# Rework of the attention loop's schedule: one step per head pair, filler work paced by a new budget, and a reordered tail

A Trainium2 kernel in Tile, reviewed for correctness before it was run.

## The reference

~~~python
import numpy as np
import jax
import jax.numpy as jnp
def _softmax(x, axis=-1):
    return jax.nn.softmax(x, axis=axis)
def _gelu(x):
    return jax.nn.gelu(x, approximate=True)
def _silu(x):
    return jax.nn.silu(x)
def _sigmoid(x):
    return jax.nn.sigmoid(x)
def _layernorm(x, axis=-1, eps=1e-5):
    m = jnp.mean(x, axis=axis, keepdims=True)
    v = jnp.var(x, axis=axis, keepdims=True)
    return (x - m) / jnp.sqrt(v + eps)
def _scatter_add(tgt, idx, src, axis=0):
    return tgt.at[idx].add(src)
def _segment_sum(src, seg, n):
    return jax.ops.segment_sum(src, seg, n)
kernel_name = 'mk_adj_resnorm_d2_adj_512_b98d68'
def setup_inputs(seed: int = 0):
    np.random.seed(seed)
    _w = jnp.asarray
    def _rec_inputs():
        import jax
        import jax.numpy as jnp
        _gk = jax.random.key(seed)
        x = -0.0002928 + 1 * jax.random.normal(jax.random.fold_in(_gk, 1), (32, 512, 512), jnp.float32)
        _a = jax.random.bernoulli(jax.random.fold_in(_gk, 2), 0.0625, (512, 512))
        _a = jnp.logical_or(_a, jnp.swapaxes(_a, -1, -2))
        _a = jnp.logical_or(_a, jnp.eye(512, dtype=bool))
        _af = _a.astype(jnp.float32)
        adj = _af
        return x, adj
    x, adj = _rec_inputs()
    def _L0_gnn_setup():
        import jax, jax.numpy as jnp
        import numpy as np
        B, N, D = (4, 2048, 512)
        H, HD = (8, 64)
        key = jax.random.key(seed)
        ks = jax.random.split(key, 6)
        x = jax.random.normal(ks[0], (B, N, D), dtype=jnp.float32)
        adj = (jax.random.uniform(ks[1], (N, N)) < 0.1).astype(jnp.float32)
        adj = jnp.maximum(adj, jnp.eye(N, dtype=jnp.float32))
        s = 0.02
        Wq = jax.random.normal(ks[2], (D, H * HD), dtype=jnp.float32) * s
        Wk = jax.random.normal(ks[3], (D, H * HD), dtype=jnp.float32) * s
        Wv = jax.random.normal(ks[4], (D, H * HD), dtype=jnp.float32) * s
        bq = jnp.zeros((H * HD,), dtype=jnp.float32)
        bk = jnp.zeros((H * HD,), dtype=jnp.float32)
        bv = jnp.zeros((H * HD,), dtype=jnp.float32)
        return {'x': x, 'adj': adj, 'Wq': Wq, 'bq': bq, 'Wk': Wk, 'bk': bk, 'Wv': Wv, 'bv': bv}
    _L0_gnn_all = _L0_gnn_setup()
    _L0_gnn_in = {k: v for k, v in _L0_gnn_all.items() if k in ('Wq', 'bq', 'Wk', 'bk', 'Wv', 'bv', )}
    del _L0_gnn_all
    def _L1_gnn_setup():
        import jax, jax.numpy as jnp
        import numpy as np
        B, N, D, O = (8, 4096, 512, 512)
        key = jax.random.key(seed)
        k1, k2, k3, k4 = jax.random.split(key, 4)
        x = jax.random.normal(k1, (B, N, D), dtype=jnp.float32)
        adj = jax.random.uniform(k2, (N, N), dtype=jnp.float32)
        weight = jax.random.normal(k3, (D, O), dtype=jnp.float32) * 0.02
        bias = jax.random.normal(k4, (O,), dtype=jnp.float32) * 0.02
        return {'x': x, 'adj': adj, 'weight': weight, 'bias': bias}
    _L1_gnn_all = _L1_gnn_setup()
    _L1_gnn_in = {k: v for k, v in _L1_gnn_all.items() if k in ('weight', 'bias', )}
    del _L1_gnn_all
    return {
        "x": x,
        "adj": adj,
        "L0_gnn_Wq": _L0_gnn_in["Wq"],
        "L0_gnn_bq": _L0_gnn_in["bq"],
        "L0_gnn_Wk": _L0_gnn_in["Wk"],
        "L0_gnn_bk": _L0_gnn_in["bk"],
        "L0_gnn_Wv": _L0_gnn_in["Wv"],
        "L0_gnn_bv": _L0_gnn_in["bv"],
        "L1_gnn_weight": _L1_gnn_in["weight"],
        "L1_gnn_bias": _L1_gnn_in["bias"],
    }
def reference(x, adj, L0_gnn_Wq, L0_gnn_bq, L0_gnn_Wk, L0_gnn_bk, L0_gnn_Wv, L0_gnn_bv, L1_gnn_weight, L1_gnn_bias):
    import jax
    import jax.numpy as jnp
    def _L0_gnn_ref(x, adj, Wq, bq, Wk, bk, Wv, bv):
        import jax, jax.numpy as jnp
        import numpy as np
        B, N, D = (4, 2048, 512)
        H, HD = (8, 64)
        b, n, _ = x.shape
        q = (x @ Wq + bq).reshape(b, n, H, HD)
        k = (x @ Wk + bk).reshape(b, n, H, HD)
        v = (x @ Wv + bv).reshape(b, n, H, HD)
        scores = jnp.einsum('bihd,bjhd->bhij', q, k) / jnp.sqrt(jnp.float32(HD))
        mask = jnp.where(adj == 0, jnp.float32(-1000000000.0), jnp.float32(0.0))
        scores = scores + mask[None, None, :, :]
        weights = jax.nn.softmax(scores, axis=-1)
        out = jnp.einsum('bhij,bjhd->bihd', weights, v)
        return out.reshape(b, n, H * HD)
    def _L1_gnn_ref(x, adj, weight, bias):
        import jax, jax.numpy as jnp
        import numpy as np
        B, N, D, O = (8, 4096, 512, 512)
        y = jnp.einsum('nm,bmd->bnd', adj, x)
        out = jnp.einsum('bnd,do->bno', y, weight) + bias
        return out
    x = _layernorm(x + _L0_gnn_ref(x, adj, L0_gnn_Wq, L0_gnn_bq, L0_gnn_Wk, L0_gnn_bk, L0_gnn_Wv, L0_gnn_bv), axis=-1)
    x = _layernorm(x + _L1_gnn_ref(x, adj, L1_gnn_weight, L1_gnn_bias), axis=-1)
    return x
~~~

## The kernel before

This version passed the check below.

~~~python
from contextlib import ExitStack
import concourse.bass as bass
import concourse.tile as tile
from concourse import mybir
from concourse.masks import make_identity
from concourse._compat import with_exitstack
FP = mybir.dt.float32
FR = mybir.dt.float32r
I32 = mybir.dt.int32
U8 = mybir.dt.uint8
AF = mybir.ActivationFunctionType
ALU = mybir.AluOpType
AX = mybir.AxisListType
EPS = 1e-5
NEG = -1.0e9
P = 128
HD = 64
GROUP = 4
BOUND = 1.0e20
def load_row(nc, pool, v, name):
    t = pool.tile([P, v.shape[0]], FP, name=name)
    nc.sync.dma_start(t, bass.AP(tensor=v.tensor, offset=v.offset, ap=[[0, P], [1, v.shape[0]]]))
    return t
def load_col(nc, pool, v, name):
    t = pool.tile([P, v.shape[0] // P], FP, name=name)
    nc.sync.dma_start(t, v.rearrange("(c p) -> p c", p=P))
    return t
def load_weight(pool, w, name, queue):
    t = pool.tile([P, w.shape[0] // P, w.shape[1]], FP, name=name)
    queue.dma_start(t, w.rearrange("(c p) f -> p c f", p=P))
    return t
@with_exitstack
def general_kernel(ctx: ExitStack, tc, x, adj, Wq, bq, Wk, bk, Wv, bv, W1, b1, out):
    nc = tc.nc
    B, N, D = x.shape
    H = Wq.shape[1] // HD
    NB, DB = N // P, D // P
    root = float(HD) ** 0.5
    consts = ctx.enter_context(tc.tile_pool(name="g_consts", bufs=1))
    work = ctx.enter_context(tc.tile_pool(name="g_work", bufs=1))
    psum = ctx.enter_context(tc.tile_pool(name="g_psum", bufs=1, space=bass.MemoryType.PSUM))
    ident = consts.tile([P, P], FP, name="g_ident")
    make_identity(nc, ident)
    eps = consts.tile([P, 1], FP, name="g_eps")
    nc.gpsimd.memset(eps, EPS)
    wq = load_weight(consts, Wq, "g_wq", nc.scalar)
    wk = load_weight(consts, Wk, "g_wk", nc.sync)
    wv = load_weight(consts, Wv, "g_wv", nc.scalar)
    w1 = load_weight(consts, W1, "g_w1", nc.scalar)
    bq_c = load_col(nc, consts, bq, "g_bq")
    bk_c = load_col(nc, consts, bk, "g_bk")
    bv_r = load_row(nc, consts, bv, "g_bv")
    b1_r = load_row(nc, consts, b1, "g_b1")
    adj_s = consts.tile([P, NB, N], FP, name="g_adj")
    nc.sync.dma_start(adj_s, adj.rearrange("(c p) m -> p c m", p=P))
    mask = consts.tile([P, NB, N], FP, name="g_mask")
    nc.vector.tensor_scalar(mask, adj_s, 0.0, NEG * root, op0=ALU.is_equal, op1=ALU.mult)
    def transpose(dst, src):
        for c in range(NB):
            pt = psum.tile([P, NB, P], FP, name="g_pt")
            for m in range(NB):
                nc.tensor.transpose(pt[:, m, :], src[:, c, m * P:(m + 1) * P], ident)
            nc.vector.tensor_copy(dst[:, :, c * P:(c + 1) * P], pt)
    def product(dst, left, right, bias=None, col=None):
        for r in range(NB):
            pm = psum.tile([P, N], FP, name="g_pm")
            for d in range(DB):
                nc.tensor.matmul(pm, left[:, d, r * P:(r + 1) * P], right[:, d, :],
                                 start=(d == 0), stop=(d == DB - 1))
            if bias is not None:
                nc.vector.tensor_add(dst[:, r, :], pm, bias)
            elif col is not None:
                nc.vector.tensor_scalar(dst[:, r, :], pm, col[:, r:r + 1], None, op0=ALU.add)
            else:
                nc.vector.tensor_copy(dst[:, r, :], pm)
    def norm(rows):
        stat = work.tile([P, NB, 2], FP, name="g_stat")
        for c in range(NB):
            st = work.tile([P, nc.vector.BN_STATS_DIM], FP, name="g_bnst")
            nc.vector.bn_stats(st, rows[:, c, :])
            nc.vector.bn_aggr(stat[:, c, :], st)
        rstd = work.tile([P, NB], FP, name="g_rstd")
        nc.scalar.activation(rstd, stat[:, :, 1], AF.Sqrt, bias=eps)
        nc.vector.reciprocal(rstd, rstd)
        for c in range(NB):
            nc.vector.tensor_scalar(rows[:, c, :], rows[:, c, :], stat[:, c, 0:1], rstd[:, c:c + 1],
                                    op0=ALU.subtract, op1=ALU.mult)
    adjT = consts.tile([P, NB, N], FP, name="g_adjT")
    transpose(adjT, adj_s)
    with tc.For_i(0, B, 1) as b:
        rows = work.tile([P, NB, D], FP, name="g_x")
        nc.sync.dma_start(rows, x[bass.ds(b, 1)].rearrange("o (c p) d -> p (o c) d", p=P))
        flip = work.tile([P, NB, N], FP, name="g_flip")
        transpose(flip, rows)
        q = work.tile([P, NB, N], FP, name="g_q")
        k = work.tile([P, NB, N], FP, name="g_k")
        v = work.tile([P, NB, D], FP, name="g_v")
        product(q, wq, flip, col=bq_c)
        product(k, wk, flip, col=bk_c)
        product(v, flip, wv, bias=bv_r)
        for c in range(NB):
            for h in range(H):
                lanes, hp = slice((h % 2) * HD, (h % 2 + 1) * HD), h // 2
                ps = psum.tile([P, N], FP, name="g_ps")
                nc.tensor.matmul(ps, q[lanes, hp, c * P:(c + 1) * P], k[lanes, hp, :], start=True, stop=True)
                neg = work.tile([P, N], FP, name="g_neg")
                nmax = work.tile([P, 1], FP, name="g_nmax")
                total = work.tile([P, 1], FP, name="g_sum")
                nc.vector.tensor_tensor_reduce(neg, ps, mask[:, c, :], scale=-1.0 / root, scalar=3.0e38,
                                               op0=ALU.add, op1=ALU.min, accum_out=nmax)
                e = work.tile([P, 1, N], FP, name="g_e")
                nc.scalar.activation(e[:, 0, :], neg, AF.Exp, bias=nmax, scale=-1.0, accum_out=total)
                pt = psum.tile([P, NB, P], FP, name="g_pt")
                for j in range(NB):
                    nc.tensor.transpose(pt[:, j, :], e[:, 0, j * P:(j + 1) * P], ident)
                et = work.tile([P, NB, P], FP, name="g_et")
                nc.vector.tensor_copy(et, pt)
                po = psum.tile([P, HD], FP, name="g_po")
                for j in range(NB):
                    nc.tensor.matmul(po, et[:, j, :], v[:, j, h * HD:(h + 1) * HD],
                                     start=(j == 0), stop=(j == NB - 1))
                nc.vector.reciprocal(total, total)
                att = work.tile([P, HD], FP, name="g_att")
                nc.vector.tensor_scalar(att, po, total, None, op0=ALU.mult)
                row = rows[:, c, h * HD:(h + 1) * HD]
                nc.vector.tensor_add(row, row, att)
        norm(rows)
        y = work.tile([P, NB, N], FP, name="g_flip")
        product(y, rows, adjT)
        for c in range(NB):
            nc.vector.tensor_add(rows[:, c, :], rows[:, c, :], b1_r)
        z = work.tile([P, NB, D], FP, name="g_v")
        product(z, y, w1)
        nc.vector.tensor_add(rows, rows, z)
        norm(rows)
        nc.sync.dma_start(out[bass.ds(b, 1)].rearrange("o (c p) d -> p (o c) d", p=P), rows)
def gnn_resnorm_kernel(tc, *args):
    nc = tc.nc
    with tc.tile_pool(name="verdict", bufs=1) as keep:
        verdict = keep.tile([1, 1], I32, name="verdict")
        fast_kernel(tc, verdict, *args)
        amiss = nc.values_load(verdict[0:1, 0:1], min_val=0, max_val=1,
                               skip_runtime_bounds_check_because="it is a comparison's result, 0 or 1")
        with tc.If(amiss > 0):
            general_kernel(tc, *args)
@with_exitstack
def fast_kernel(ctx: ExitStack, tc, verdict, x, adj, Wq, bq, Wk, bk, Wv, bv, W1, b1, out):
    nc = tc.nc
    B, N, D = x.shape
    H = Wq.shape[1] // HD
    HP = H // 2
    NB = N // P
    DB = D // P
    assert N == 512 and D == 512 and H * HD == D
    root = float(HD) ** 0.5
    consts = ctx.enter_context(tc.tile_pool(name="consts", bufs=1))
    work = ctx.enter_context(tc.tile_pool(name="work", bufs=2))
    psum = ctx.enter_context(tc.tile_pool(name="psum", bufs=1, space=bass.MemoryType.PSUM))
    ctx.enter_context(tc.manual_schedule())
    def bank(*shape):
        return psum.tile([P, *shape], FP, name="bank", tag="bank", bufs=3)
    X = {}
    def load(b, by_block=False):
        X[b] = work.tile([P, NB, D], FP, name="xs", bufs=4)
        if by_block:
            for c in range(NB):
                nc.sync.dma_start(X[b][:, c, :], x[b, c * P:(c + 1) * P, :])
        else:
            nc.sync.dma_start(X[b], x[b].rearrange("(c p) d -> p c d", p=P))
    load(0, by_block=True)
    wq = load_weight(consts, Wq, "wq", nc.sync)
    wk = load_weight(consts, Wk, "wk", nc.sync)
    bq_c = load_col(nc, consts, bq, "bq_c")
    bk_c = load_col(nc, consts, bk, "bk_c")
    adj_s = work.tile([P, NB, N], FP, name="yT", bufs=1)
    nc.sync.dma_start(adj_s, adj.rearrange("(c p) m -> p c m", p=P))
    wv = load_weight(consts, Wv, "wv", nc.sync)
    bv_r = load_row(nc, consts, bv, "bv_r")
    for b in range(1, min(3, B)):
        load(b)
    w1 = load_weight(consts, W1, "w1", nc.sync)
    b1_r = load_row(nc, consts, b1, "b1_r")
    ident = consts.tile([P, P], FP, name="ident")
    make_identity(nc, ident)
    ones = consts.tile([P, P // GROUP], FP, name="ones")
    nc.gpsimd.memset(ones, 1.0)
    eps = consts.tile([P, 1], FP, name="eps")
    nc.gpsimd.memset(eps, EPS)
    sums = consts.tile([P, B * (H // GROUP)], FP, name="sums")
    inverses = consts.tile([P, NB, GROUP], FP, name="inverses")
    nc.gpsimd.memset(inverses, 0.0)
    adjT = consts.tile([P, NB, N], FR, name="adjT")
    inexact = consts.tile([P, NB], FP, name="inexact")
    edge = consts.tile([P, NB, N], U8, name="edge")
    def adjacency(c):
        pt = bank(NB, P)
        for m in range(NB):
            nc.tensor.transpose(pt[:, m, :], adj_s[:, c, m * P:(m + 1) * P], ident)
        block = adjT[:, :, c * P:(c + 1) * P]
        nc.vector.tensor_copy(block, pt)
        cut = work.tile([P, NB, P], FP, name="attT", bufs=3)
        nc.vector.tensor_tensor(cut, pt, block.bitcast(FP), op=ALU.not_equal)
        nc.vector.tensor_reduce(inexact[:, c:c + 1], cut, axis=AX.XY, op=ALU.add)
        nc.vector.tensor_scalar(edge[:, :, c * P:(c + 1) * P], pt, 0.0, None, op0=ALU.not_equal)
    XT, QT, KT, V = {}, {}, {}, {}
    def x_transpose(b, c):
        if c == 0:
            XT[b] = work.tile([P, DB, N], FP, name="xT", bufs=1)
        pt = bank(DB, P)
        for d in range(DB):
            nc.tensor.transpose(pt[:, d, :], X[b][:, c, d * P:(d + 1) * P], ident)
        nc.scalar.activation(XT[b][:, :, c * P:(c + 1) * P], pt, AF.Copy)
    def project_qk(b, hp, which):
        w, bias, store, name = (wq, bq_c, QT, "qT") if which == 0 else (wk, bk_c, KT, "kT")
        if hp == 0:
            store[b] = work.tile([P, HP, N], FP, name=name)
        pm = bank(N)
        for d in range(DB):
            nc.tensor.matmul(pm, w[:, d, hp * P:(hp + 1) * P], XT[b][:, d, :],
                             start=(d == 0), stop=(d == DB - 1))
        if which == 0:
            nc.scalar.activation(store[b][:, hp, :], pm, AF.Identity, bias=bias[:, hp:hp + 1])
        else:
            nc.vector.tensor_scalar(store[b][:, hp, :], pm, bias[:, hp:hp + 1], None, op0=ALU.add)
    def project_v(b, c):
        if c == 0:
            V[b] = work.tile([P, NB, D], FP, name="v")
        pm = bank(D)
        for d in range(DB):
            nc.tensor.matmul(pm, XT[b][:, d, c * P:(c + 1) * P], wv[:, d, :],
                             start=(d == 0), stop=(d == DB - 1))
        nc.vector.tensor_add(V[b][:, c, :], pm, bv_r)
    def flips(b):
        return [(x_transpose, b, c) for c in range(NB)] if b < B else []
    def projections(b):
        if b >= B:
            return []
        units = [(project_qk, b, hp, w) for hp in range(HP) for w in range(2)]
        return units + [(project_v, b, c) for c in range(NB)]
    STAT, HIGH, LOW = {}, {}, {}
    def statistics(b, which, c):
        if b + which not in STAT:
            STAT[b + which] = work.tile([P, 2 * NB, 2], FP, name="stat", bufs=3)
        st = work.tile([P, nc.vector.BN_STATS_DIM], FP, name="bnst")
        nc.vector.bn_stats(st, X[b][:, c, :])
        nc.vector.bn_aggr(STAT[b + which][:, which * NB + c, :], st)
    def normalise(t, slots):
        lo, hi = slots[0], slots[-1] + 1
        rstd = work.tile([P, 2 * NB], FP, name="rstd")
        nc.scalar.activation(rstd[:, lo:hi], STAT[t][:, lo:hi, 1], AF.Sqrt, bias=eps)
        nc.vector.reciprocal(rstd[:, lo:hi], rstd[:, lo:hi])
        for slot in slots:
            row = X[t - slot // NB][:, slot % NB, :]
            nc.vector.tensor_scalar(row, row, STAT[t][:, slot, 0:1], rstd[:, slot:slot + 1],
                                    op0=ALU.subtract, op1=ALU.mult)
    def split(b):
        high = HIGH[b] = work.tile([P, NB, D], FR, name="high", bufs=1)
        low = LOW[b] = work.tile([P, NB, D], FR, name="low", bufs=1)
        nc.scalar.activation(high, X[b], AF.Copy)
        nc.vector.tensor_sub(low, X[b], high.bitcast(FP))
    def store(b, blocks=None):
        for c in blocks or ():
            nc.sync.dma_start(out[b, c * P:(c + 1) * P, :], X[b][:, c, :])
        if blocks is None:
            nc.sync.dma_start(out[b].rearrange("(c p) d -> p c d", p=P), X[b])
    YT = {}
    def aggregate(b, d):
        if d == 0:
            YT[b] = work.tile([P, DB, N], FP, name="yT", bufs=1)
        pm = bank(N)
        for part in (LOW[b], HIGH[b]):
            for m in range(NB):
                nc.tensor.matmul(pm, part[:, m, d * P:(d + 1) * P], adjT[:, m, :],
                                 start=(part is LOW[b] and m == 0), stop=(part is HIGH[b] and m == NB - 1))
        nc.scalar.activation(YT[b][:, d, :], pm, AF.Copy)
        if d == DB - 1:
            for c in range(NB):
                nc.gpsimd.tensor_add(X[b][:, c, :], X[b][:, c, :], b1_r)
    def convolve(b, c):
        pm = bank(D)
        for d in range(DB):
            nc.tensor.matmul(pm, YT[b][:, d, c * P:(c + 1) * P], w1[:, d, :],
                             start=(d == 0), stop=(d == DB - 1))
        nc.vector.tensor_add(X[b][:, c, :], pm, X[b][:, c, :])
        statistics(b, 1, c)
    def aggregation(b):
        return [(aggregate, b, d) for d in range(DB)] if b >= 0 else []
    def convolution(b):
        return [(convolve, b, c) for c in range(NB)] if b >= 0 else []
    E, ES, PO, AT, TOTAL, INVERSE = {}, {}, {}, {}, {}, {}
    def scores(b, hp, half):
        for j in (2 * half, 2 * half + 1):
            ps = psum.tile([P, 2, N], FP, name="ps", bufs=2)
            for s in range(2):
                lanes = slice(s * HD, (s + 1) * HD)
                nc.tensor.matmul(ps[:, s, :], KT[b][lanes, hp, j * P:(j + 1) * P], QT[b][lanes, hp, :],
                                 start=True, stop=True)
            e = E[b, hp, j] = work.tile([P, 2, N], FP, name="e", bufs=6)
            nc.scalar.activation(e, ps, AF.Exp, scale=1.0 / root)
            nc.vector.tensor_mul(e, e, edge[:, j, None, :].to_broadcast([P, 2, N]))
            if j == 1:
                ES[b, hp] = work.tile([P, 2, N], FP, name="es", bufs=3)
                nc.gpsimd.tensor_add(ES[b, hp], E[b, hp, 0], e)
            elif j > 1:
                nc.gpsimd.tensor_add(ES[b, hp], ES[b, hp], e)
    def attend(b, hp, half):
        if half == 0:
            PO[b, hp] = psum.tile([P, N], FP, name="po", bufs=1)
        po = PO[b, hp]
        for j in (2 * half, 2 * half + 1):
            e = E.pop((b, hp, j))
            for s in range(2):
                h = 2 * hp + s
                nc.tensor.matmul(po[s * HD:(s + 1) * HD, :], V[b][:, j, h * HD:(h + 1) * HD], e[:, s, :],
                                 start=(j == 0), stop=(j == NB - 1))
        if half == 1:
            AT[b, hp] = work.tile([P, N], FP, name="attT", bufs=3)
            nc.scalar.activation(AT[b, hp], po, AF.Copy)
    def add_up(b, g):
        width = P // GROUP
        pm = bank(N)
        for h in range(GROUP):
            es = ES[b, (g * GROUP + h) // 2][:, h % 2, :]
            nc.tensor.matmul(pm[h * width:(h + 1) * width, :], ones, es, start=True, stop=True,
                             tile_position=(0, h * width))
        for hp in range(g * GROUP // 2, (g + 1) * GROUP // 2):
            ES.pop((b, hp))
        total = TOTAL[b, g] = work.tile([P, N], FP, name="total", bufs=1)
        at = b * (H // GROUP) + g
        nc.scalar.activation(total, pm, AF.Copy, accum_out=sums[:, at:at + 1])
    def invert(b, g):
        total = TOTAL.pop((b, g))
        pt = bank(NB, GROUP, P // GROUP)
        for c in range(NB):
            nc.tensor.transpose(pt[:, c, :, :], total[:, c * P:(c + 1) * P], ident)
        inverse = INVERSE[b, g] = work.tile([P, NB, GROUP], FP, name="inverse")
        nc.vector.reciprocal(inverse, pt[:, :, :, 0])
        nc.gpsimd.tensor_add(inverses, inverses, inverse)
    def residual(b, hp):
        at = AT.pop((b, hp))
        pt = bank(NB, 2, HD)
        for c in range(NB):
            nc.tensor.transpose(pt[:, c, :, :], at[:, c * P:(c + 1) * P], ident)
        first = 2 * hp % GROUP
        inverse = INVERSE[b, 2 * hp // GROUP][:, :, first:first + 2]
        nc.vector.tensor_mul(pt, pt, inverse[:, :, :, None].to_broadcast([P, NB, 2, HD]))
        cols = X[b][:, :, hp * P:(hp + 1) * P]
        nc.vector.tensor_add(cols, pt.rearrange("p c s d -> p c (s d)"), cols)
        if hp == HP - 1:
            for c in range(NB):
                statistics(b, 0, c)
    def judge():
        seen = consts.tile([P, 3], FP, name="seen")
        nc.vector.tensor_reduce(seen[:, 0:1], sums, axis=AX.X, op=ALU.add)
        nc.vector.tensor_reduce(seen[:, 1:2], inverses, axis=AX.XY, op=ALU.add)
        nc.vector.tensor_reduce(seen[:, 2:3], inexact, axis=AX.X, op=ALU.add)
        well = consts.tile([P, 3], FP, name="well")
        nc.vector.tensor_scalar(well[:, 0:2], seen[:, 0:2], BOUND, None, op0=ALU.is_le)
        nc.vector.tensor_scalar(well[:, 2:3], seen[:, 2:3], 0.0, None, op0=ALU.is_equal)
        nc.vector.tensor_mul(well[:, 0:1], well[:, 0:1], well[:, 1:2])
        nc.vector.tensor_mul(well[:, 0:1], well[:, 0:1], well[:, 2:3])
        pm = bank(N)
        nc.tensor.matmul(pm[0:1, 0:1], well[:, 0:1], ones[:, 0:1], start=True, stop=True)
        nc.vector.tensor_scalar(verdict, pm[0:1, 0:1], P - 0.5, None, op0=ALU.is_lt)
    def run(units):
        for unit in units:
            unit[0](*unit[1:])
    first = projections(0)
    run(flips(0) + first[:4])
    for c in range(NB):
        adjacency(c)
        run(first[4 + 2 * c:6 + 2 * c])
    run(flips(1))
    per_batch = 2 * HP
    steps = [(b, hp, half) for b in range(B) for hp in range(HP) for half in range(2)]
    scores(*steps[0])
    for i, (b, hp, half) in enumerate(steps):
        at = i % per_batch
        last = b == B - 1
        if at == 0:
            units = [(u, 1.0) for u in projections(b + 1)]
            gather, turn = aggregation(b - 1), flips(b + 2)
            for k in range(NB):
                units += [(u, 0.6) for u in gather[k:k + 1]] + [(u, 0.15) for u in turn[k:k + 1]]
            if not last:
                units += [(u, 1.0) for u in convolution(b - 1)]
            begin = 2.0 if last else 0.0
            share = sum(w for _, w in units) / (per_batch - begin)
            done = 0.0
        if at == 3 and b > 0 and b + 2 < B:
            load(b + 2)
        def work_until(part):
            nonlocal done
            while units and done < share * (at + part - begin) - 0.01:
                unit, w = units.pop(0)
                run([unit])
                done += w
        group = (b, hp // 2 - 1) if hp >= 2 else (b - 1, H // GROUP - 1)
        ended = hp % 2 == 0 and group[0] >= 0
        if i + 1 < len(steps):
            scores(*steps[i + 1])
        work_until(0.4)
        attend(b, hp, half)
        if ended and half == 0:
            add_up(*group)
        if ended and half == 1:
            residual(group[0], 2 * group[1])
        work_until(1.0)
        if ended and half == 0:
            invert(*group)
        if ended and half == 1:
            residual(group[0], 2 * group[1] + 1)
            if group[1] > 0:
                t = group[0]
                normalise(t, range(2 * NB if t > 0 else NB))
                split(t)
                if t > 0:
                    store(t - 1)
    t = B - 1
    rest = convolution(t - 1)
    add_up(t, 1)
    run(rest[:2])
    invert(t, 1)
    residual(t, 2)
    residual(t, 3)
    run(rest[2:])
    normalise(t, range(NB))
    split(t)
    if t > 0:
        normalise(t, range(NB, 2 * NB))
        store(t - 1)
    judge()
    run(aggregation(t))
    for c in range(NB):
        convolve(t, c)
        normalise(t + 1, [NB + c])
        store(t, [c])
_INS = ["x", "adj", "L0_gnn_Wq", "L0_gnn_bq", "L0_gnn_Wk", "L0_gnn_bk", "L0_gnn_Wv", "L0_gnn_bv",
        "L1_gnn_weight", "L1_gnn_bias"]
def kernel(**inputs):
    import numpy as np
    import concourse.bacc as bacc
    from concourse.bass_utils import run_bass_kernel_spmd
    nc = bacc.Bacc("TRN2", target_bir_lowering=False, num_devices=1)
    arrays, args = {}, []
    for name in _INS:
        a = np.ascontiguousarray(inputs[name])
        arrays[f"in_{name}_dram"] = a
        args.append(nc.dram_tensor(f"in_{name}_dram", a.shape, mybir.dt.from_np(a.dtype), kind="ExternalInput").ap())
    shape = arrays["in_x_dram"].shape
    args.append(nc.dram_tensor("out_dram", shape, FP, kind="ExternalOutput").ap())
    with tile.TileContext(nc) as tc:
        gnn_resnorm_kernel(tc, *args)
    r = run_bass_kernel_spmd(nc, [arrays], core_ids=[0])
    return r.results[0]["out_dram"]
~~~

## The change

The loop now advances one head pair at a time. It issues half of the next pair's scores, the whole attend of the current pair, and then the other half of the scores. Each group of four heads is summed, inverted and added to the residual in the same step that ends it, so the transposed attention output needs only two buffers. Projections, aggregation, transposes and convolution of neighbouring batches fill the tensor engine's gaps, paced by `work_until`. The last pair leaves the loop early and the tail finishes the last two batches.

~~~diff
--- before.py
+++ after.py
@@ -197,9 +197,9 @@
         for m in range(NB):
             nc.tensor.transpose(pt[:, m, :], adj_s[:, c, m * P:(m + 1) * P], ident)
         block = adjT[:, :, c * P:(c + 1) * P]
         nc.vector.tensor_copy(block, pt)
-        cut = work.tile([P, NB, P], FP, name="attT", bufs=3)
+        cut = work.tile([P, NB, P], FP, name="attT")
         nc.vector.tensor_tensor(cut, pt, block.bitcast(FP), op=ALU.not_equal)
         nc.vector.tensor_reduce(inexact[:, c:c + 1], cut, axis=AX.XY, op=ALU.add)
         nc.vector.tensor_scalar(edge[:, :, c * P:(c + 1) * P], pt, 0.0, None, op0=ALU.not_equal)
     XT, QT, KT, V = {}, {}, {}, {}
@@ -286,9 +286,9 @@
     def aggregation(b):
         return [(aggregate, b, d) for d in range(DB)] if b >= 0 else []
     def convolution(b):
         return [(convolve, b, c) for c in range(NB)] if b >= 0 else []
-    E, ES, PO, AT, TOTAL, INVERSE = {}, {}, {}, {}, {}, {}
+    E, ES, AT, TOTAL, INVERSE = {}, {}, {}, {}, {}
     def scores(b, hp, half):
         for j in (2 * half, 2 * half + 1):
             ps = psum.tile([P, 2, N], FP, name="ps", bufs=2)
             for s in range(2):
@@ -302,21 +302,18 @@
                 ES[b, hp] = work.tile([P, 2, N], FP, name="es", bufs=3)
                 nc.gpsimd.tensor_add(ES[b, hp], E[b, hp, 0], e)
             elif j > 1:
                 nc.gpsimd.tensor_add(ES[b, hp], ES[b, hp], e)
-    def attend(b, hp, half):
-        if half == 0:
-            PO[b, hp] = psum.tile([P, N], FP, name="po", bufs=1)
-        po = PO[b, hp]
-        for j in (2 * half, 2 * half + 1):
+    def attend(b, hp):
+        po = psum.tile([P, N], FP, name="po", bufs=1)
+        for j in range(NB):
             e = E.pop((b, hp, j))
             for s in range(2):
                 h = 2 * hp + s
                 nc.tensor.matmul(po[s * HD:(s + 1) * HD, :], V[b][:, j, h * HD:(h + 1) * HD], e[:, s, :],
                                  start=(j == 0), stop=(j == NB - 1))
-        if half == 1:
-            AT[b, hp] = work.tile([P, N], FP, name="attT", bufs=3)
-            nc.scalar.activation(AT[b, hp], po, AF.Copy)
+        AT[b, hp] = work.tile([P, N], FP, name="attT")
+        nc.scalar.activation(AT[b, hp], po, AF.Copy)
     def add_up(b, g):
         width = P // GROUP
         pm = bank(N)
         for h in range(GROUP):
@@ -369,69 +366,69 @@
     run(flips(0) + first[:4])
     for c in range(NB):
         adjacency(c)
         run(first[4 + 2 * c:6 + 2 * c])
+    pairs = [(b, hp) for b in range(B) for hp in range(HP)]
+    scores(*pairs[0], 0)
     run(flips(1))
-    per_batch = 2 * HP
-    steps = [(b, hp, half) for b in range(B) for hp in range(HP) for half in range(2)]
-    scores(*steps[0])
-    for i, (b, hp, half) in enumerate(steps):
-        at = i % per_batch
-        last = b == B - 1
-        if at == 0:
+    scores(*pairs[0], 1)
+    for i, (b, hp) in enumerate(pairs):
+        if hp == 0:
             units = [(u, 1.0) for u in projections(b + 1)]
             gather, turn = aggregation(b - 1), flips(b + 2)
             for k in range(NB):
                 units += [(u, 0.6) for u in gather[k:k + 1]] + [(u, 0.15) for u in turn[k:k + 1]]
-            if not last:
+            if b < B - 1:
                 units += [(u, 1.0) for u in convolution(b - 1)]
-            begin = 2.0 if last else 0.0
-            share = sum(w for _, w in units) / (per_batch - begin)
+            whole = sum(w for _, w in units)
             done = 0.0
-        if at == 3 and b > 0 and b + 2 < B:
+        if hp == 1 and b > 0 and b + 2 < B:
             load(b + 2)
         def work_until(part):
             nonlocal done
-            while units and done < share * (at + part - begin) - 0.01:
+            begin = whole * hp / HP + (0.25 if hp % 2 else 0.0)
+            end = whole * (hp + 1) / HP + (0.0 if hp % 2 else 0.25)
+            while units and done < begin + (end - begin) * part - 0.3:
                 unit, w = units.pop(0)
                 run([unit])
                 done += w
-        group = (b, hp // 2 - 1) if hp >= 2 else (b - 1, H // GROUP - 1)
-        ended = hp % 2 == 0 and group[0] >= 0
-        if i + 1 < len(steps):
-            scores(*steps[i + 1])
-        work_until(0.4)
-        attend(b, hp, half)
-        if ended and half == 0:
-            add_up(*group)
-        if ended and half == 1:
-            residual(group[0], 2 * group[1])
+        after = pairs[i + 1] if i + 1 < len(pairs) else None
+        if after:
+            scores(*after, 0)
+        attend(b, hp)
+        if hp % 2:
+            add_up(b, hp // 2)
+        if after:
+            scores(*after, 1)
+        else:
+            break
+        if hp % 2:
+            work_until(0.35)
+            invert(b, hp // 2)
+            work_until(0.6)
+            residual(b, hp - 1)
+            residual(b, hp)
         work_until(1.0)
-        if ended and half == 0:
-            invert(*group)
-        if ended and half == 1:
-            residual(group[0], 2 * group[1] + 1)
-            if group[1] > 0:
-                t = group[0]
-                normalise(t, range(2 * NB if t > 0 else NB))
-                split(t)
-                if t > 0:
-                    store(t - 1)
+        if hp == HP - 1:
+            run([u for u, _ in units])
+            normalise(b, range(2 * NB if b > 0 else NB))
+            split(b)
+            if b > 0:
+                store(b - 1)
     t = B - 1
     rest = convolution(t - 1)
-    add_up(t, 1)
     run(rest[:2])
     invert(t, 1)
     residual(t, 2)
     residual(t, 3)
-    run(rest[2:])
     normalise(t, range(NB))
     split(t)
+    run(rest[2:])
     if t > 0:
         normalise(t, range(NB, 2 * NB))
         store(t - 1)
+    run(aggregation(t))
     judge()
-    run(aggregation(t))
     for c in range(NB):
         convolve(t, c)
         normalise(t + 1, [NB + c])
         store(t, [c])
~~~

## The check

The check is the build for the chip, then a run in the instruction-level simulator with its race detector on. The run must end, and the outputs must be finite and agree with the reference within bounds. The ways it can end:

A. it passes
B. a data race: two accesses to the same memory (SBUF, PSUM or DRAM) that nothing orders, a PSUM bank conflict among them
C. a semaphore race: a wait that different increments can meet, or an increment or clear that is not ordered with a wait and can change what the wait sees
D. deadlock or hang: instructions wait on each other for ever, whether the build finds the cycle, the simulator stops, or the run times out
E. NaN or inf turns up in an output or on the way
F. wrong values: finite, but they differ from the reference by more than the check allows
G. a read of memory that was never written or still holds another tile's data, or an access out of bounds
H. the build refuses the kernel: no space, an operand or instruction that the hardware rules do not allow, or a check of the builder such as low-precision accumulation
I. the chip stops the program with an error

## The review, before the run

The schedule is manual, so code order is issue order. The two questions are whether every tile's last reader precedes the next use of its slot, and whether every producer is issued before its consumer.

**Slots**
- `attT` now has 2 buffers. `AT[b,0]` and `AT[b,1]` are both consumed by `residual(b, hp - 1)` and `residual(b, hp)` at hp=1, before `attend(b, 2)`. Pairs 2 and 3 behave the same way. Each `cut` tile is read at once. Safe.
- `e` has 6. Four belong to the current pair and two come from `scores(*after, 0)`. `attend` pops four before `scores(*after, 1)`. Safe.
- `es` has 3. The peak is pairs 0, 1 and 2 just before `add_up(b, 0)` frees two. Safe.
- `total`, `po`, `inverse`, `high` and `low` each have their last reader issued before the next writer.
- PSUM is full at 3 `bank` + 2×2 `ps` + 1 `po` = 8 banks. Every bank tile is evacuated in the function that takes it.
- `po` opens two groups in one bank, on partitions 0–63 and 64–127. The Trainium skill's "PSUM — Partial Sum Buffer" page puts the clear per bank and quadrant, so they do not disturb each other.

**Order of producers**
- `load(b + 2)` is issued at hp=1, after `store(b - 2)` at the end of batch b-1. With a middle-batch budget of 19, only five units run at hp=0, all projections. `flips(b + 2)` therefore cannot precede its load.
- `scores(b+1, 0, 0)` at hp=3 needs the first two projection units, which are done by then.
- `xT` has one slot. All projections of b+1 precede `flips(b + 2)` in the list. At start-up all 12 units of `projections(0)` run before `flips(1)`.
- In batches 0 to 30, `run([u for u, _ in units])` drains the remainder before `normalise` and `split`.

**The last batch deserves the least trust.** Its final pair takes `else: break` before any `work_until` and before the drain. With b = 31, `projections(32)` and `flips(33)` are empty and convolution is excluded. `units` is therefore four `aggregate(30, d)` at 0.6 each, and `whole` = 2.4.
- hp=0: begin 0, end 0.85, limit 0.55. One unit runs, done = 0.6.
- hp=1: begin 0.85, end 1.2. At part 0.35 the limit is 0.6725, so a second unit runs and done = 1.2. The later limits 0.76 and 0.90 add nothing.
- hp=2: begin 1.2, end 2.05, limit 1.75. A third unit runs, done = 1.8, and the loop stops.
- hp=3: `attend`, `add_up`, `break`.

`aggregate(30, 3)` is still in `units`, and nothing after the loop runs it. The tail goes straight to `rest = convolution(t - 1)` and `run(rest[:2])`. The old code paced the last batch over the steps that remained and reached 2.39 on its final step, so all four ran.

`convolve(30, 0)` multiplies `YT[b][:, d, c * P:(c + 1) * P]` for d = 0..3. `YT[30][:, 3, :]` has no writer. `yT` has a single slot, so those bytes still hold `YT[29]`'s fourth block. The simulator refuses a read of an earlier tile's bytes, so the run should stop at the d=3 matmul.

The skipped unit also carried the `nc.gpsimd.tensor_add(X[b][:, c, :], X[b][:, c, :], b1_r)` for batch 30. If the read were tolerated, batch 30 would come out finite and wrong: a quarter of the contraction would be stale and the bias missing. `judge` does not look at this, so the fallback kernel would not rescue it.

**Numerics elsewhere.** The order of accumulation and the `sums`, `inverses` and `inexact` tests are unchanged. Moving `judge()` after `aggregation(t)` is harmless, because it reads only finished statistics.

Chances: A 3%, B 2%, C 1%, D 3%, E 1%, F 7%, G 81%, H 2%, I 0%.

Forecast: G.

## The result

The version read memory that it had not written, or went out of bounds.

~~~text
RuntimeError: Attempt to read data for sbuf tensor yT_13435 (id: 1465) accessed memory that's potentially conflicting with
  - yT_13218 (line 269, id: 1438)
~~~

## The repair

A later version passed the same check. Against the failing version:

~~~diff
--- before.py
+++ after.py
@@ -379,14 +379,14 @@
                 units += [(u, 0.6) for u in gather[k:k + 1]] + [(u, 0.15) for u in turn[k:k + 1]]
             if b < B - 1:
                 units += [(u, 1.0) for u in convolution(b - 1)]
-            whole = sum(w for _, w in units)
+            share = sum(w for _, w in units) / (HP if b < B - 1 else HP - 1)
             done = 0.0
         if hp == 1 and b > 0 and b + 2 < B:
             load(b + 2)
         def work_until(part):
             nonlocal done
-            begin = whole * hp / HP + (0.25 if hp % 2 else 0.0)
-            end = whole * (hp + 1) / HP + (0.0 if hp % 2 else 0.25)
+            begin = share * hp + (0.25 if hp % 2 else 0.0)
+            end = share * (hp + 1) + (0.0 if hp % 2 else 0.25)
             while units and done < begin + (end - begin) * part - 0.3:
                 unit, w = units.pop(0)
                 run([unit])
@@ -414,6 +414,7 @@
             split(b)
             if b > 0:
                 store(b - 1)
+    run([u for u, _ in units])
     t = B - 1
     rest = convolution(t - 1)
     run(rest[:2])
~~~

## Which parts matter

Each of these was run through the same check:

- only the part of the repair at lines 417 to 417 (from `t = B - 1`) of the failing version: passed the check

## Why

**Fault.** The last batch leaves the loop with one filler unit still in `units`, and nothing after the loop runs it. In the last step `after` is `None`, so `else: break` comes before every `work_until` of that step. It also comes before `run([u for u, _ in units])`, which drains the remainder in batches 0 to 30.

**Count.** `x` has 32 batches, so the last one is b = 31. `projections(32)` and `flips(33)` are empty, and the convolution is kept out by `if b < B - 1`. Four units remain, `aggregate(30, 0)` to `aggregate(30, 3)`, at 0.6 each, so `whole` is 2.4. The bound is `begin + (end - begin) * part - 0.3`.

- hp=0: begin 0, end 0.85, bound 0.55. One unit runs and `done` is 0.6.
- hp=1: begin 0.85, end 1.2. The bounds are 0.6725, 0.76 and 0.90. One unit runs and `done` is 1.2.
- hp=2: begin 1.2, end 2.05, bound 1.75. One unit runs and `done` is 1.8.
- hp=3: `break`.

The budget spreads the work over four steps, but only three of them call `work_until`. `aggregate(30, 3)` is never issued.

**How the message arises.** `YT[b]` is tagged `yT` with `bufs=1`, so `YT[30]` takes the bytes of `YT[29]` at its first write. Blocks 0 to 2 are written and block 3 is not. In the tail, `rest = convolution(t - 1)` and `run(rest[:2])` start `convolve(30, 0)`, which reads `YT[b][:, d, c * P:(c + 1) * P]` for d = 0 to 3. The d = 3 operand lies in bytes last written for the earlier tile. The message fits this: a read of one `yT` tile conflicts with another `yT` tile.

**The repair.** The line that cures it is `run([u for u, _ in units])` before `t = B - 1`. Alone, it passed the same check. It issues `aggregate(30, 3)` before the convolution reads `YT[30]`, and before `split(t)` takes the single `high` and `low` slots that this unit reads. The same unit holds `nc.gpsimd.tensor_add(X[b][:, c, :], X[b][:, c, :], b1_r)`, so the bias for batch 30 is restored too. The missing work is really done, so this is a cure and not a silencing of the checker.

The `share` lines were not needed for the pass. In batches 0 to 30 they give the same limits as before. In the last batch they divide by `HP - 1`, so `share` is 0.8:

- hp=0: bound 0.75, two units.
- hp=1: last bound 1.3, one unit.
- hp=2: bound 2.35, one unit.

By this count they would also issue all four units and leave the drain empty in the full repair. That part alone was not run. Their remaining effect is pacing.

**Not settled.** The message names neither batch numbers nor the reading instruction. That the pair is `YT[30]` over `YT[29]`, read by the d = 3 matmul, comes from the count above. The passing run of the drain alone supports it.

## On a chip

It would very likely do harm, with no error raised: the d = 3 matmuls for batch 30 would use batch 29's bytes and the bias would be missing, so that batch would come out finite and wrong. `judge` tests only `sums`, `inverses` and `inexact`, none of which this fault touches, so it would not make the fallback kernel replace the result. This rests on the code; no chip run is shown.

## The review in hindsight

The forecast and the cause were right. The deciding step was to walk `work_until` through the last batch with real numbers, where three calling steps end at 1.8 of 2.4, and then to look for a drain after the loop and find none. Comparing with the old limit of 2.39 on its final step showed that the earlier version had no such remainder. The review also traced the missing unit's second effect, the bias add inside `aggregate`, which the message does not reveal. Its placing of the stop at the d = 3 matmul is sound by count, though the message names the two tiles and not the reading instruction. No real flaw appears in the review.

## What to carry to other kernels

When work is paced from a queue by a budget, count the trips that really call the pacer, and treat the last trip separately if it leaves the loop early. Check that the queue is drained on every way out of the loop, before the first consumer of what it produces. A slack term such as the 0.3 here can hold back a whole unit, so work out the final limit against the queue's total weight. In a tag with a single buffer, a producer that never ran can leave the previous tile's bytes for the consumer to read.
